# A change to a kernel

A Trainium2 kernel in Tile. Each change is traced through the code before it is run; then its result is given, and at the end why.

## The inputs

The reference program's inputs, by name, type and shape:

~~~text
L0_attn_hidden_states: float32 [4, 256, 256]
L0_attn_w_qkv: float32 [768, 256]
L0_attn_q_norm_w: float32 [256]
L0_attn_k_norm_w: float32 [256]
L0_attn_w_o: float32 [256, 256]
L0_ffn_w_up_q: int32 [1024, 256]
L0_ffn_w_up_scale: float32 [1024, 4]
L0_ffn_b_up: float32 [1024]
L0_ffn_w_up_lora_a: float32 [256, 16]
L0_ffn_w_up_lora_b: float32 [16, 1024]
L0_ffn_w_down_q: int32 [256, 1024]
L0_ffn_w_down_scale: float32 [256, 16]
L0_ffn_b_down: float32 [256]
L0_ffn_w_down_lora_a: float32 [1024, 16]
L0_ffn_w_down_lora_b: float32 [16, 256]
L1_attn_W_xproj: float32 [160, 256]
L1_attn_b_xproj: float32 [160]
L1_attn_W_dt: float32 [256, 128]
L1_attn_b_dt: float32 [256]
L1_attn_A_log: float32 [256, 16]
L1_ffn_ln1_w: float32 [256]
L1_ffn_ln2_w: float32 [256]
L1_ffn_Wq: float32 [256, 4096]
L1_ffn_Wk: float32 [256, 512]
L1_ffn_Wv: float32 [256, 512]
L1_ffn_Wo: float32 [4096, 256]
L1_ffn_Wr: float32 [256, 32]
L1_ffn_expert_bias: float32 [32]
L1_ffn_Wg: float32 [32, 256, 128]
L1_ffn_Wu: float32 [32, 256, 128]
L1_ffn_Wd: float32 [32, 128, 256]
L1_ffn_Wsg: float32 [256, 128]
L1_ffn_Wsu: float32 [256, 128]
L1_ffn_Wsd: float32 [128, 256]
~~~

## The kernel

This version passes the check below. Parts that the changes do not touch are left out, as marked.

~~~python
import math
from contextlib import ExitStack
import concourse.bass as bass
from concourse import mybir
from concourse.masks import make_identity
from concourse._compat import with_exitstack
F32 = mybir.dt.float32
I32 = mybir.dt.int32
BF16 = mybir.dt.bfloat16
AF = mybir.ActivationFunctionType
ALU = mybir.AluOpType
AX = mybir.AxisListType
SYNC = mybir.DependencyInfo(mybir.DependencyClass.Sync, mybir.DependencyReason.DATA)
P = 128
B = 4
S = 256
D = 256
ORDER = mybir.DependencyInfo(mybir.DependencyClass.NoSync, mybir.DependencyReason.SCHED_ONLY)
NT = B * S // P
BIG = 1e30
NH0 = 16
HD0 = 16
FF = 1024
DR = 128
NS = 16
NH = 32
KVH = 4
HD = 128
NE = 32
TOPK = 8
CAP = B * S
FEWEST = B * S * TOPK // P
TILES = FEWEST + NE - 1
EARLY = ((B - 1) * S * TOPK - NE * (P - 1)) // P
ROW = D + NE + 1
SUMS = 4
PAIRS = NH // 2
OPEN_AT = 26
@with_exitstack
def block_kernel(ctx: ExitStack, tc, out, a):
    nc = tc.nc
    V, A, G, T = nc.vector, nc.scalar, nc.gpsimd, nc.tensor
    const = ctx.enter_context(tc.tile_pool(name="const", bufs=1, side="left"))
    stat = ctx.enter_context(tc.tile_pool(name="stat", bufs=4, side="left"))
    l1w = ctx.enter_context(tc.tile_pool(name="l1w", bufs=1, side="left"))
    gen = ctx.enter_context(tc.tile_pool(name="gen", bufs=8, side="left"))
    dram = ctx.enter_context(tc.tile_pool(name="dram", bufs=1, space=bass.MemoryType.DRAM))
    psum = ctx.enter_context(tc.tile_pool(name="psum", bufs=2, space=bass.MemoryType.PSUM))
    def ps(name, tag="w"):
        return psum.tile([P, 512], F32, tag=tag, name=name, bufs=6 if tag == "w" else 2)
    def g2(name, dtype=F32):
        return gen.tile([P, 512], dtype, tag="g2", name=name)
    def halves(t):
        return t.rearrange("p (t d) -> p t d", t=2)
    def load(pool, src, shape, name, dtype=F32, bufs=None):
        t = pool.tile(shape, dtype, tag=name, name=name, bufs=bufs)
        nc.sync.dma_start(out=t, in_=src)
        return t
    A.preload_act_table_set("natural_log_exp_and_others")
    x = const.tile([P, NT, D], F32, tag="x", name="x")
    x_dram = a["x"].rearrange("(t p) d -> p t d", p=P)
    def load_x(b):
        nc.sync.dma_start(out=x[:, 2 * b : 2 * b + 2, :], in_=x_dram[:, 2 * b : 2 * b + 2, :])
    load_x(0)
    early = ExitStack()
    l0w = early.enter_context(tc.tile_pool(name="l0w", bufs=1, side="right"))
    wqkv = load(l0w, a["wqkvT"].rearrange("(c p) n -> p c n", p=P), [P, 2, 3 * D], "wqkv")
    rc0 = load(l0w, a["rope0c"].rearrange("p (t k d) -> p t k d", t=2, k=2), [P, 2, 2, HD0], "rc0")
    rs0 = load(l0w, a["rope0s"].rearrange("p (t k d) -> p t k d", t=2, k=2), [P, 2, 2, HD0], "rs0")
    qkw = load(l0w, a["qkw"].partition_broadcast(P), [P, 2 * D], "qkw")
    wo0 = l0w.tile([P, NH0 // 4, D], F32, tag="wo0", name="wo0")
    ident = const.tile([P, P], F32, tag="ident", name="ident")
    make_identity(nc, ident)
    masks = const.tile([P, 4 * P], F32, tag="masks", name="masks")
    G.memset(masks, 0.0)
    for c in (1, 3):
        G.affine_select(
            out=masks[:, c * P : (c + 1) * P], in_=masks[:, c * P : (c + 1) * P],
            pattern=[[-1, P]], compare_op=ALU.is_ge, fill=BIG, base=0, channel_multiplier=1,
        )
    G.affine_select(
        out=masks[:, 2 * P : 3 * P], in_=masks[:, 2 * P : 3 * P],
        pattern=[[1, P]], compare_op=ALU.is_gt, fill=BIG, base=0, channel_multiplier=-1,
    )
    mask_first = masks[:, P : 2 * P]
    mask_window = masks[:, 2 * P : 4 * P]
    mask_causal = masks[:, 0 : 2 * P]
    ones16 = const.tile([P, P], BF16, tag="ones16", name="ones16")
    before16 = const.tile([P, P], BF16, tag="before16", name="before16")
    G.memset(ones16, 1.0)
    G.memset(before16, 1.0)
    G.affine_select(
        out=before16, in_=before16, pattern=[[1, P]], compare_op=ALU.is_gt, fill=0.0,
        base=0, channel_multiplier=-1,
    )
    part = const.tile([P, 1], F32, tag="part", name="part")
    parti = const.tile([P, 1], I32, tag="parti", name="parti")
    G.iota(parti, pattern=[[0, 1]], base=0, channel_multiplier=1)
    G.tensor_copy(part, parti)
    enum = const.tile([P, NE], F32, tag="enum", name="enum")
    enumi = const.tile([P, NE], I32, tag="enumi", name="enumi")
    G.iota(enumi, pattern=[[1, NE]], base=0, channel_multiplier=0)
    G.tensor_copy(enum, enumi)
    base1 = const.tile([P, NE], F32, tag="base1", name="base1")
    V.tensor_scalar(base1, enum, float(CAP), 1.0, ALU.mult, ALU.add)
    ones_ne = const.tile([P, NE], F32, tag="ones_ne", name="ones_ne")
    V.memset(ones_ne, 1.0)
    chosen = const.tile([P, NE], F32, tag="chosen", name="chosen")
    V.memset(chosen, 0.0)
    slots = dram.tile([NE * CAP, ROW], F32, tag="slots", name="slots")
    sums = [dram.tile([CAP + P, D], F32, tag=f"sum{j}", name=f"sum{j}") for j in range(SUMS)]
    def rsqrt(ve, n, name):
        y = stat.tile([P, n], F32, tag=f"rsq_y{n}", name=f"{name}_y")
        t = stat.tile([P, n], F32, tag=f"rsq_t{n}", name=f"{name}_t")
        r = stat.tile([P, n], F32, tag=f"rsq_r{n}", name=f"{name}_r")
        A.activation(t, ve, AF.Ln)
        A.activation(y, t, AF.Exp, scale=-0.5)
        V.tensor_tensor(t, y, y, ALU.mult)
        V.tensor_tensor(t, t, ve, ALU.mult)
        V.tensor_scalar(t, t, -0.5, 1.5, ALU.mult, ALU.add)
        V.tensor_tensor(r, y, t, ALU.mult)
        return r
    def layer_norm(dst, src, name):
        st = stat.tile([P, 2, 6], F32, tag="ln_st", name=f"{name}_st")
        mv = stat.tile([P, 2, 2], F32, tag="ln_mv", name=f"{name}_mv")
        ve = stat.tile([P, 2], F32, tag="ln_ve", name=f"{name}_ve")
        for t in range(2):
# ... lines 128 to 135 left out
    def rms_scale(src, eps, name):
        ss = stat.tile([P, 2], F32, tag="rms_ss", name=f"{name}_ss")
        ve = stat.tile([P, 2], F32, tag="rms_ve", name=f"{name}_ve")
        junk = g2(f"{name}_junk")
        for t in range(2):
            A.activation(junk[:, 0:D], src[:, t, :], AF.Square, accum_out=ss[:, t : t + 1])
        V.tensor_scalar(ve, ss, 1.0 / D, eps, ALU.mult, ALU.add)
        return rsqrt(ve, 2, name)
    def transposed(src, name):
        pt = halves(ps(name))
        for t in range(2):
            for c in range(2):
                T.transpose(
                    pt[:, c, t * P : (t + 1) * P], src[:, t, c * P : (c + 1) * P], ident
                )
        return pt
    def rows(b):
        return x[:, 2 * b : 2 * b + 2, :]
    w_up = l0w.tile([P, 2, FF], F32, tag="w_up", name="w_up")
    w_dn = l0w.tile([P, FF // P, D], F32, tag="w_dn", name="w_dn")
    def dequantise(deq):
# ... lines 157 to 163 left out
        for c in range(2):
            for h in range(2):
                cols = slice(h * 512, (h + 1) * 512)
                q = deq.tile([P, 512], I32, tag=f"upq{c}_{h}", name=f"upq{c}_{h}")
                s = deq.tile([P, 512], F32, tag=f"ups{c}_{h}", name=f"ups{c}_{h}")
                nc.sync.dma_start(out=q, in_=a["upq"][c * P : (c + 1) * P, cols])
                for j in range(2):
                    nc.sync.dma_start(
                        out=s[j * 64 : (j + 1) * 64, :],
                        in_=a["ups"][2 * c + j, cols].partition_broadcast(64),
                    )
                parts.append((q, s))
        for k in range(4):
            q = halves(deq.tile([P, 512], I32, tag=f"dnq{k}", name=f"dnq{k}"))
            s = halves(deq.tile([P, 512], F32, tag=f"dns{k}", name=f"dns{k}"))
# ... lines 179 to 186 left out
        for c in range(2):
            for h in range(2):
                cols = slice(h * 512, (h + 1) * 512)
                q, s = parts[2 * c + h]
                V.scalar_tensor_tensor(s, q, -7.5, s, ALU.add, ALU.mult)
                pl = ps(f"lora_up{c}_{h}")
                T.matmul(pl, up_a[:, c * P : (c + 1) * P], up_b[:, cols], start=True, stop=True)
                V.tensor_tensor(w_up[:, c, cols], s, pl, ALU.add)
                yield
        for k in range(4):
# ... lines 197 to 199 left out
            for i in range(2):
                r = 2 * k + i
                T.matmul(pl[:, i, :], dn_a[:, r * P : (r + 1) * P], dn_b, start=True, stop=True)
            V.tensor_tensor(w_dn[:, 2 * k : 2 * k + 2, :], s, pl, ALU.add)
            yield
    l0 = early.enter_context(tc.tile_pool(name="l0", bufs=1, side="right"))
    sets = []
    def l0_set(pool):
        i = len(sets)
        qpads = [pool.tile([P, NH0, 32], F32, tag=f"qpad{t}", name=f"qpad{i}_{t}") for t in range(2)]
        kpads = [pool.tile([P, NH0, 32], F32, tag=f"kpad{t}", name=f"kpad{i}_{t}") for t in range(2)]
        v = pool.tile([P, 2, NH0, 32], F32, tag="v", name=f"l0_v{i}")
        for pad in kpads:
            G.memset(pad, -1.0)
        for pad in qpads:
            G.memset(pad, 0.0)
        G.memset(v, 0.0)
        G.memset(v[:, :, :, HD0 : HD0 + 1], 1.0)
        sets.append({"pool": pool, "qpads": qpads, "kpads": kpads, "v": v})
    def l0_project(b, seq):
        xn = halves(g2(f"l0_xn{b}"))
        layer_norm(xn, rows(b), f"l0_ln{b}")
        yield
        pT = transposed(xn, f"l0_pT{b}")
        xT = halves(g2(f"l0_xT{b}"))
        A.copy(xT, pT)
        kept = sets[min(b, 1)]
        pool, qpads, kpads, v_sb = kept["pool"], kept["qpads"], kept["kpads"], kept["v"]
        qT = pool.tile([P, NH0 // 4, S], F32, tag="qkT", name=f"l0_qT{b}", bufs=2)
        kT = pool.tile([P, NH0 // 4, S], F32, tag="qkT", name=f"l0_kT{b}", bufs=2)
        def products(t):
            tok = slice(t * P, (t + 1) * P)
            pqk = ps(f"l0_pqk{b}_{t}")
            pv = ps(f"l0_pv{b}_{t}")[:, :D]
            for c in range(2):
                T.matmul(pqk, xT[:, c, tok], wqkv[:, c, 0 : 2 * D], start=c == 0, stop=c == 1)
            for c in range(2):
                T.matmul(pv, xT[:, c, tok], wqkv[:, c, 2 * D :], start=c == 0, stop=c == 1)
            A.copy(v_sb[:, t, :, 0:HD0], pv.rearrange("p (h d) -> p h d", h=NH0))
            return pqk, rms_scale(halves(pqk), 1e-6, f"l0_rms{b}_{t}")
        def rotate(t, pqk, r):
            qn = g2(f"l0_qn{b}_{t}").rearrange("p (k h d) -> p k h d", k=2, h=NH0)
            qf = qn.rearrange("p k h d -> p k (h d)")
            for k in range(2):
                V.scalar_tensor_tensor(
                    qf[:, k, :], pqk[:, k * D : (k + 1) * D], r[:, k : k + 1],
                    qkw[:, k * D : (k + 1) * D], ALU.mult, ALU.mult,
                )
            t1 = g2(f"l0_t1{b}_{t}").rearrange("p (k h d) -> p k h d", k=2, h=NH0)
            t2 = g2(f"l0_t2{b}_{t}").rearrange("p (k h d) -> p k h d", k=2, h=NH0)
            half = HD0 // 2
            def table(tab, lo, n):
                return tab[:, t, :, lo : lo + n].unsqueeze(2).to_broadcast([P, 2, NH0, n])
            V.tensor_tensor(t1, qn, table(rc0, 0, HD0), ALU.mult)
            V.tensor_tensor(t2[:, :, :, 0:half], qn[:, :, :, half:], table(rs0, 0, half), ALU.mult)
            V.tensor_tensor(
                t2[:, :, :, half:], qn[:, :, :, 0:half], table(rs0, half, half), ALU.mult
            )
            for k, pad in ((0, qpads[t]), (1, kpads[t])):
                G.tensor_tensor(pad[:, :, 0:HD0], t1[:, k], t2[:, k], ALU.add)
        def turn_both(t):
            tok = slice(t * P, (t + 1) * P)
            turn_heads(qT[:, :, tok], qpads[t], f"l0_ptr{b}_{t}_0", V.tensor_copy)
            turn_heads(kT[:, :, tok], kpads[t], f"l0_ptr{b}_{t}_1", A.copy)
        yield
        p0 = products(0)
        yield
        rotate(0, *p0)
        p1 = products(1)
        yield
        rotate(1, *p1)
        yield
        turn_both(0)
        yield
        turn_both(1)
        yield
        seq.update(qT=qT, kT=kT, v=v_sb, pads=qpads)
    def turn_heads(dst, pad, name, copy):
        ptr = ps(name).rearrange("p (j t) -> p j t", j=4)
        src = pad.rearrange("p (j h) d -> p j (h d)", j=4)
        for j in range(4):
            T.transpose(ptr[:, j, :], src[:, j, :], ident)
        copy(dst, ptr)
    def l0_pair(u):
        return [(2 * u + i, 32 * ((2 * u + i) % 4)) for i in range(2)], u // 2
    def l0_lowest(b, u, seq):
        pair, j = l0_pair(u)
        qT, kT = seq["qT"], seq["kT"]
        scs = [ps(f"l0_sc{b}_{h}") for h, _ in pair]
        for q, cols in ((0, slice(0, P)), (1, slice(P, 3 * P))):
            for (h, r0), sc in zip(pair, scs):
                rows_ = slice(r0, r0 + HD0)
                T.matmul(
                    sc[:, cols], qT[rows_, j, q * P : (q + 1) * P],
                    kT[rows_, j, 0 : cols.stop - cols.start], start=True, stop=True,
                )
        for (h, _), sc in zip(pair, scs):
            junk = l0.tile([P, 3 * P], F32, tag="junk", name=f"l0_junk{b}_{h}", bufs=1)
            for t, cols, mask in ((0, slice(0, P), mask_first), (1, slice(P, 3 * P), mask_window)):
                V.tensor_tensor_reduce(
                    junk[:, cols], sc[:, cols], mask, 1.0, 3.0e38,
                    ALU.add, ALU.min, seq["pads"][t][:, h, HD0 : HD0 + 1],
                )
    def l0_softmax(b, u, seq):
        pair, j = l0_pair(u)
        qT, kT = seq["qT"], seq["kT"]
        scs = [ps(f"l0_sT{b}_{h}") for h, _ in pair]
        for k, cols in ((0, slice(0, 3, 2)), (1, slice(1, 2))):
            for (h, r0), sc in zip(pair, scs):
                rows_ = slice(r0, r0 + HD0 + 1)
                T.matmul(
                    sc.rearrange("p (c q) -> p c q", c=4)[:, cols, :],
                    kT[rows_, j, k * P : (k + 1) * P], qT[rows_, j, k * P :],
                    start=True, stop=True,
                )
        pr = l0.tile([P, 6, P], F32, tag="pr", name=f"l0_pr{b}_{u}", bufs=3)
        for i, sc in enumerate(scs):
            A.activation(
                pr[:, i::2, :], sc[:, 0 : 3 * P].rearrange("p (c q) -> p c q", c=3),
                AF.Exp, scale=-1.0,
            )
        G.affine_select(
            out=pr[:, 0:4, :], in_=pr[:, 0:4, :], pattern=[[0, 4], [1, P]],
            compare_op=ALU.is_ge, fill=0.0, base=0, channel_multiplier=-1,
        )
        G.affine_select(
            out=pr[:, 4:6, :], in_=pr[:, 4:6, :], pattern=[[0, 2], [-1, P]],
            compare_op=ALU.is_gt, fill=0.0, base=0, channel_multiplier=1,
        )
        return pr
    def l0_values(b, u, seq, pr):
        pair, j = l0_pair(u)
        av, v_sb = seq["av"], seq["v"]
        for k in range(2):
            for i, (h, r0) in enumerate(pair):
                T.matmul(
                    av[r0 : r0 + 32, j % 2, k * P :], v_sb[:, k, h, :],
                    pr[:, i::4, :] if k == 0 else pr[:, 2 + i, :],
                    start=k == 0, stop=k == 1, skip_group_check=True,
                )
    def l0_divide(b, j2, seq):
        o, oT = g2(f"l0_o{b}_{j2}"), g2(f"l0_oT{b}_{j2}")
        A.copy(o, seq["av"].rearrange("p j q -> p (j q)"))
        den = ps(f"l0_den{b}_{j2}")
        T.matmul(den, spread, o, start=True, stop=True)
        V.reciprocal(oT, den)
        V.tensor_tensor(oT, oT, o, ALU.mult)
        seq[j2] = halves(oT)
    def l0_close(b, seq):
        po = halves(ps(f"l0_po{b}"))
        for t in range(2):
            for j in range(4):
                T.matmul(
                    po[:, t, :], seq[j // 2][:, j % 2, t * P : (t + 1) * P], wo0[:, j, :],
                    start=j == 0, stop=j == 3,
                )
        V.tensor_tensor(rows(b), rows(b), po, ALU.add)
    def l0_attention(b):
        seq = {}
        yield from l0_project(b, seq)
        for u in range(NH0 // 2):
            l0_lowest(b, u, seq)
            yield
        for t in range(2):
            turn_heads(
                seq["qT"][:, :, t * P : (t + 1) * P], seq["pads"][t], f"l0_ptr{b}_{t}_2",
                V.tensor_copy if t == 0 else A.copy,
            )
        prs = {}
        for u in range(NH0 // 2 + 2):
            if u < NH0 // 2:
                prs[u] = l0_softmax(b, u, seq)
            if u >= 2:
                i = u - 2
                if i % 4 == 0:
                    seq["av"] = halves(ps(f"l0_av{b}_{i // 4}", "acc"))
                l0_values(b, i, seq, prs.pop(i))
                if i % 4 == 3:
                    l0_divide(b, i // 4, seq)
            yield
        l0_close(b, seq)
    def feed_forward(b):
        xn = halves(g2(f"ff_xn{b}"))
        layer_norm(xn, rows(b), f"ff_ln{b}")
        yield
        pT = transposed(xn, f"ff_pT{b}")
        xT = halves(g2(f"ff_xT{b}"))
        A.copy(xT, pT)
        G.tensor_tensor(rows(b), rows(b), b_dn.unsqueeze(1).to_broadcast([P, 2, D]), ALU.add)
        yield
        NF = FF // P
        hTs = {}
        for f2 in range(NF // 2 + 1):
            if f2 < NF // 2:
                pu = halves(ps(f"ff_pu{b}_{f2}"))
                hT = halves(l0.tile([P, 2 * S], F32, tag="hT", name=f"ff_hT{b}_{f2}", bufs=2))
                for i in range(2):
                    f = 2 * f2 + i
                    for c in range(2):
                        T.matmul(
                            pu[:, i, :], w_up[:, c, f * P : (f + 1) * P], xT[:, c, :],
                            start=c == 0, stop=c == 1,
                        )
# ... lines 403 to 408 left out
            if f2 > 0:
                for i in range(2):
                    f = 2 * f2 - 2 + i
                    for t in range(2):
                        T.matmul(
                            pd[:, t, :], hTs[f2 - 1][:, i, t * P : (t + 1) * P], w_dn[:, f, :],
                            start=f == 0 and t == 0, stop=f == NF - 1 and t == 1,
                            skip_group_check=True,
                        )
            yield
        V.tensor_tensor(rows(b), rows(b), pd, ALU.add)
    def scan(b):
# ... lines 421 to 436 left out
        bc = sw.tile([96, S], BF16, tag="bc", name=f"sm_bc{b}", bufs=2)
# ... lines 438 to 444 left out
        dt = halves(sw.tile([P, 2 * S], F32, tag="dt", name=f"sm_dt{b}"))
        u = halves(sw.tile([P, 2 * S], F32, tag="u", name=f"sm_u{b}"))
# ... lines 447 to 449 left out
        for c in range(2):
            T.matmul(pd[:, c, :], wdt[:, c * P : (c + 1) * P], dr, start=True, stop=True)
        for c in range(2):
            A.activation(z[:, c, :], pd[:, c, :], AF.Identity, bias=bdt[:, c : c + 1])
# ... lines 454 to 464 left out
        y = sw.tile([P, 2, S], F32, tag="y", name=f"sm_y{b}")
        for n in range(NS):
            pbc = halves(ps(f"sm_pbc{b}_{n}"))
            for i in range(2):
                k = i * NS + n
                T.matmul(
                    pbc[:, i, :], sel[:, k : k + 1].to_broadcast([96, P]), bc,
                    start=True, stop=True,
                )
            da = decays[n % 3]
# ... lines 475 to 478 left out
            w = sw.tile([P, 2, S], F32, tag="w", name=f"sm_w{b}_{n}")
            V.tensor_tensor(w, u, pbc[:, 0:1, :].to_broadcast([P, 2, S]), ALU.mult)
            hs = sw.tile([P, 2, S], F32, tag="hs", name=f"sm_h{b}_{n}")
            V.tensor_tensor_scan(
# ... lines 483 to 485 left out
            hc = y if n == 0 else sw.tile([P, 2, S], F32, tag="hc", name=f"sm_hc{b}_{n}", bufs=2)
            V.tensor_tensor(hc, hs, pbc[:, 1:2, :].to_broadcast([P, 2, S]), ALU.mult)
            if n > 0:
                G.tensor_tensor(y, y, hc, ALU.add)
            yield
        yield
        py = halves(ps(f"sm_py{b}"))
        for t in range(2):
            for c in range(2):
                T.transpose(
                    py[:, t, c * P : (c + 1) * P], y[:, c, t * P : (t + 1) * P], ident
                )
        V.tensor_tensor(rows(b), rows(b), py, ALU.add)
    def rope(src, which, name):
        n = src.shape[1]
        cos = rope1[:, 2 * which, :]
        sin = rope1[:, 2 * which + 1, :]
        t1 = halves(l1.tile([P, 2 * S], F32, tag="t", name=f"{name}_t1", bufs=3))[:, :n, :]
        t2 = halves(l1.tile([P, 2 * S], F32, tag="t", name=f"{name}_t2", bufs=3))[:, :n, :]
        dst = l1.tile([P, n, S], F32, tag=f"rot{n}", name=f"{name}_rot", bufs=2)
        V.tensor_tensor(t1, src, cos.unsqueeze(1).to_broadcast([P, n, S]), ALU.mult)
        for lo, hi in ((0, 64), (64, 0)):
            V.tensor_tensor(
                t2[lo : lo + 64], src[hi : hi + 64],
                sin[hi : hi + 64].unsqueeze(1).to_broadcast([64, n, S]), ALU.mult,
            )
        G.tensor_tensor(dst, t1, t2, ALU.add)
        return dst
    def open1(b):
        xn = l1.tile([P, 2, D], F32, tag="xn", name=f"at_xn{b}", bufs=2)
# ... lines 516 to 522 left out
        hT = l1.tile([P, 2, S], F32, tag="hT", name=f"at_hT{b}", bufs=2)
# ... lines 524 to 526 left out
        v_sb = l1.tile([P, 2, KVH * HD], F32, tag="v", name=f"at_v{b}", bufs=2)
# ... lines 528 to 536 left out
    def keys(b, g, hT):
        pk = ps(f"at_pk{b}_{g}")[:, :S].unsqueeze(1)
        for c in range(2):
            T.matmul(
                pk[:, 0, :], wk[:, c, g * HD : (g + 1) * HD], hT[:, c, :],
                start=c == 0, stop=c == 1,
            )
        return rope(pk, 1, f"at_k{b}_{g}")
    wq_dram = a["Wq"].rearrange("(c p) n -> p c n", p=P)
    wo_dram = a["Wo"].rearrange("(h p) n -> p h n", p=P)
    def queries(b, h0, hT):
        wq = l1.tile([P, 2, 2 * HD], F32, tag="wq", name=f"at_wq{b}_{h0}", bufs=3)
        nc.sync.dma_start(out=wq, in_=wq_dram[:, :, h0 * HD : (h0 + 2) * HD])
        pq = halves(ps(f"at_pq{b}_{h0}"))
        for i in range(2):
            for c in range(2):
                T.matmul(
                    pq[:, i, :], wq[:, c, i * HD : (i + 1) * HD], hT[:, c, :],
                    start=c == 0, stop=c == 1,
                )
        return rope(pq, 0, f"at_q{b}_{h0}")
    def outputs(b, h0):
        wo = l1.tile([P, 2, D], F32, tag="wo", name=f"at_wo{b}_{h0}", bufs=4)
        nc.sync.dma_start(out=wo, in_=wo_dram[:, h0 : h0 + 2, :])
        return wo
    scaled = []
    def softmax1(b, h0, qT, kT):
        nm = f"{b}_{h0}"
        low = stat.tile([P, 4], F32, tag="at_low", name=f"at_low{nm}")
        den = stat.tile([P, 4], F32, tag="at_den", name=f"at_den{nm}")
        rden = stat.tile([P, 4], F32, tag="at_rden", name=f"at_rden{nm}")
        prs = []
        spans = ((0, slice(0, P), mask_first), (1, slice(P, 3 * P), mask_causal))
        for i in range(2):
            sc = ps(f"at_sc{nm}_{i}")
            T.matmul(sc[:, 0:P], qT[:, i, 0:P], kT[:, 0, 0:P], start=True, stop=True)
            T.matmul(sc[:, P : 3 * P], qT[:, i, P:S], kT[:, 0, :], start=True, stop=True)
            pr = l1.tile([P, 3 * P], F32, tag="pr", name=f"at_pr{nm}_{i}", bufs=5)
            for t, cols, mask in spans:
                k = 2 * i + t
                V.tensor_tensor_reduce(
                    pr[:, cols], sc[:, cols], mask, 1.0, 3.0e38,
                    ALU.add, ALU.min, low[:, k : k + 1],
                )
                A.activation(
                    pr[:, cols], pr[:, cols], AF.Exp, scale=-1.0,
                    bias=low[:, k : k + 1], accum_out=den[:, k : k + 1],
                )
            prs.append(pr)
        V.reciprocal(rden, den)
        for i in range(2):
            for t, cols, _ in spans:
                k = 2 * i + t
                if t == 0:
                    scaled.append(G.tensor_scalar(
                        prs[i][:, cols], prs[i][:, cols], rden[:, k : k + 1], None, ALU.mult
                    ).ins)
                else:
                    A.activation(
                        prs[i][:, cols], prs[i][:, cols], AF.Copy, scale=rden[:, k : k + 1]
                    )
        return prs
    def flip1(b, h0, prs):
# ... lines 600 to 602 left out
        for i in range(2):
            for t in range(2):
                T.transpose(
                    pa[:, i, t * P : (t + 1) * P], prs[i][:, t * P : (t + 1) * P], ident
                )
        for i in range(2):
            T.transpose(pb[:, i, :], prs[i][:, 2 * P :], ident)
        pT0 = l1.tile([P, 2, S], F32, tag="pT0", name=f"at_pT0{nm}", bufs=2)
        pT1 = l1.tile([P, 2, P], F32, tag="pT1", name=f"at_pT1{nm}", bufs=2)
# ... lines 612 to 614 left out
    def values1(b, h0, v_sb, pT):
        nm, g = f"{b}_{h0}", h0 // (NH // KVH)
        cols = slice(g * HD, (g + 1) * HD)
        pav = halves(ps(f"at_pav{nm}"))
        T.matmul(pav, v_sb[:, 0, cols], pT[0], start=True, stop=False)
        T.matmul(pav[:, :, P:], v_sb[:, 1, cols], pT[1], start=False, stop=True)
        oT = l1.tile([P, 2, S], F32, tag="oT", name=f"at_oT{nm}", bufs=2)
        A.copy(oT, pav)
        return oT
    def project1(h0, po, oT, wo):
        for i in range(2):
            for t in range(2):
                T.matmul(
                    po[:, t, :], oT[:, i, t * P : (t + 1) * P], wo[:, i, :],
                    start=h0 + i == 0 and t == 0, stop=h0 + i == NH - 1 and t == 1,
                    skip_group_check=True,
                )
    zero = l1w.tile([P, ROW], F32, tag="zero", name="zero")
    G.memset(zero, 0.0)
    def zeros():
        fills = [slots[e * CAP : (e + 1) * CAP, :] for e in range(NE)]
        fills += [t[:, :] for t in sums]
        for dst in fills:
            n = dst.shape[0] // P
            nc.sync.dma_start(
                out=dst.rearrange("(p k) d -> p k d", k=n),
                in_=zero[:, 0 : dst.shape[1]].unsqueeze(1).to_broadcast([P, n, dst.shape[1]]),
            )
            yield
    def close1(b, xn, po):
# ... lines 645 to 647 left out
        row = l1w.tile([P, 2, ROW], F32, tag="row", name=f"mo_row{b}", bufs=2)
# ... lines 649 to 655 left out
        yield
        yield from route(b, row)
    def plan(nm, n, early):
        def small(name, n=NE, dtype=F32):
            return end[0].tile([P, n], dtype, tag=f"plan_{name}", name=f"{nm}_{name}", bufs=1)
        c16 = stat.tile([P, NE], BF16, tag="mo_chosen16", name=f"{nm}_c16", bufs=1)
        V.tensor_copy(c16, chosen)
        pc = ps(f"{nm}_pc")[:, 0:NE]
        T.matmul(pc, ones16, c16, start=True, stop=True)
        yield
        count, tiles, cum, junk = small("count"), small("tiles"), small("cum"), small("junk")
        ti = small("ti", dtype=I32)
        ex, one = small("ex", 1), small("one")
# ... lines 669 to 679 left out
        yield
        V.tensor_scalar(junk, cum, part, None, ALU.is_le)
        V.tensor_reduce(ex, junk, AX.X, ALU.add)
        V.tensor_scalar(one, enum, ex, None, ALU.is_equal)
        yield
        V.tensor_tensor(cum, cum, tiles, ALU.subtract)
        if early:
            V.tensor_scalar(taken, cum, -1.0, float(EARLY), ALU.mult, ALU.add)
            V.tensor_scalar(taken, taken, 0.0, None, ALU.max)
            V.tensor_tensor(taken, taken, tiles, ALU.min)
        else:
            V.tensor_tensor(cum, cum, taken, ALU.subtract)
        yield
        V.tensor_tensor(junk, one, cum, ALU.mult)
        V.tensor_reduce(j, junk, AX.X, ALU.add)
        V.tensor_tensor(j, part, j, ALU.subtract)
        V.tensor_scalar(j, j, float(P), None, ALU.mult)
# ... lines 697 to 700 left out
        else:
            live = small("live", 1)
            V.tensor_tensor(junk, one, count, ALU.mult)
            V.tensor_reduce(used, junk, AX.X, ALU.add)
            V.tensor_scalar(live, ex, float(NE) - 0.5, None, ALU.is_lt)
            V.tensor_tensor(vals[:, 1:2], ex, live, ALU.mult)
# ... lines 707 to 712 left out
        for q in range(rows_of):
            T.matmul(
                pv[:, q, :], vals[:, q : q + 1].to_broadcast([P, P]), ident[:, 0:n],
                start=True, stop=True,
            )
        yield
        which = end[0].tile([P, n], F32, tag=f"{nm}_which", name=f"{nm}_which", bufs=1)
        V.tensor_copy(which, pv[:, 1, :])
        regs = end[0].tile([1, 2, n], I32, tag=f"{nm}_regs", name=f"{nm}_regs", bufs=1)
# ... lines 722 to 727 left out
        arm = end[0].tile([1, 1], I32, tag="arm", name="arm", bufs=1)
        V.tensor_scalar(arm, total[0:1], float(EARLY - FEWEST), None, ALU.add)
        yield
        lo = end[0].tile([P, n], F32, tag="lo", name="lo", bufs=1)
        hi = end[0].tile([P, n], F32, tag="hi", name="hi", bufs=1)
# ... lines 733 to 737 left out
    taken = stat.tile([P, NE], F32, tag="taken", name="taken", bufs=1)
    LATE = -(-(TILES - EARLY) // 4) * 4
    tables, end = [], []
    scatters = []
    def route(b, row):
        nm = f"mo{b}"
        def small(name, shape=(P, 2, NE), dtype=F32):
            return stat.tile(list(shape), dtype, tag=f"mo_{name}", name=f"{nm}_{name}", bufs=1)
        pl = ps(f"{nm}_pl")[:, 0 : 2 * NE].rearrange("p (t e) -> p t e", t=2)
        for t in range(2):
            tok = slice((2 * b + t) * P, (2 * b + t + 1) * P)
            for c in range(2):
                T.matmul(pl[:, t, :], tT[:, c, tok], wr[:, c, :], start=c == 0, stop=c == 1)
        score, biased, left = small("score"), small("biased"), small("left")
        mask, mask16 = small("mask"), small("mask16", dtype=BF16)
        chosen16 = small("chosen16", (P, NE), BF16)
        wt, slot = row[:, :, D : D + NE], small("slot")
# ... lines 755 to 758 left out
        V.reciprocal(score, score)
        V.tensor_tensor(biased, score, eb.unsqueeze(1).to_broadcast([P, 2, NE]), ALU.add)
        for t in range(2):
            V.max(top[:, t, :], biased[:, t, :])
            V.match_replace(left[:, t, :], top[:, t, :], biased[:, t, :], -3.0e38)
        V.tensor_tensor(mask, left, biased, ALU.not_equal)
        V.tensor_copy(mask16, mask)
        V.tensor_copy(chosen16, chosen)
        V.tensor_tensor(wt, mask, score, ALU.mult)
        V.tensor_reduce(tot, wt, AX.X, ALU.add)
        V.reciprocal(rtot, tot)
        V.tensor_tensor(wt, wt, rtot.unsqueeze(2).to_broadcast([P, 2, NE]), ALU.mult)
        yield
        rank = ps(f"{nm}_rank")[:, 0 : 2 * NE].rearrange("p (t e) -> p t e", t=2)
        for t in range(2):
            T.matmul(rank[:, t, :], before16, mask16[:, t, :], start=True, stop=False)
            if t == 1:
                T.matmul(rank[:, t, :], ones16, mask16[:, 0, :], start=False, stop=False)
            T.matmul(rank[:, t, :], ones16, chosen16, start=False, stop=True)
        for t in range(2):
            V.tensor_tensor(chosen, chosen, mask[:, t, :], ALU.add)
        V.tensor_tensor(slot, rank, base1.unsqueeze(1).to_broadcast([P, 2, NE]), ALU.add)
        V.tensor_tensor(slot, slot, mask, ALU.mult)
        at = small("at", (P, 2, TOPK), I32)
        for t in range(2):
            V.max(tops[:, t, :], slot[:, t, :])
            V.tensor_scalar(at[:, t, :], tops[:, t, :], -1.0, None, ALU.add)
            V.tensor_scalar(
                row.bitcast(I32)[:, t, D + NE :], part, float((2 * b + t) * P), None, ALU.add
            )
        if b == B - 2:
            for _ in plan("early", EARLY, True):
                pass
        for t in range(2):
            for k in range(TOPK):
                inst = G.indirect_dma_start(
                    out=slots, out_offset=bass.IndirectOffsetOnAxis(ap=at[:, t, k : k + 1], axis=0),
                    in_=row[:, t, :], in_offset=None,
                ).ins
# ... lines 798 to 801 left out
                tc.add_manual_dep(inst, scaled[-1].name, ORDER, reason="spreads the transfers")
# ... lines 803 to 808 left out
        for _ in open1(0):
# ... lines 810 to 841 left out
    def chain(*streams):
        for s in streams:
            yield from s
    def timed(stream, *pieces):
        marks = [lo + (hi - lo) * i / n for lo, hi, n in pieces for i in range(n)]
        return [stream, marks, 0, False]
    def play(must, may=()):
        live = [e for e in (*must, *may) if not e[3]]
        while any(e in live for e in must):
            one = min(live, key=lambda e: e[1][min(e[2], len(e[1]) - 1)])
            one[2] += 1
            if next(one[0], live) is live:
                live.remove(one)
                one[3] = True
    b_up = load(l0w, a["bup"], [P, FF // P], "b_up")
    b_dn = load(l0w, a["bdn"].partition_broadcast(P), [P, D], "b_dn")
    spread = l0.tile([P, 4, 32], F32, tag="spread", name="spread")
    for r in range(4):
        G.tensor_copy(
            spread[:, r, :], ident[:, 32 * r + HD0 : 32 * r + HD0 + 1].to_broadcast([P, 32])
        )
    spread = spread.rearrange("p r c -> p (r c)")
    G.memset(wo0, 0.0)
    for r in range(4):
        nc.sync.dma_start(
            out=wo0[32 * r : 32 * r + HD0], in_=a["woT"].rearrange("(j r d) n -> r d j n", r=4, d=HD0)[r]
        )
    tT = const.tile([P, 2, B * S], F32, tag="tT", name="tT")
    for b in range(1, B):
        load_x(b)
    wx = l1w.tile([P, 2, DR + 96], F32, tag="wx", name="wx")
    bx2 = l1w.tile([96, 1], F32, tag="bx2", name="bx2")
    sel = l1w.tile([96, 2 * NS], BF16, tag="sel", name="sel")
    na = l1w.tile([P, 2, NS], F32, tag="na", name="na")
    decays = [
        l1w.tile([P, 2, S], F32, tag=f"decay{i}", name=f"decay{i}") for i in range(3)
    ]
    with tc.tile_pool(name="deq", bufs=1, side="left") as deq:
        l0_set(deq)
        l0_set(l0)
        first = l0_attention(0)
        ready = dequantise(deq)
        second = l0_attention(1)
        play(
            [timed(first, (0, 24, 27)), timed(ready, (1, 21, 10))],
            [timed(second, (12, 36, 27))],
        )
    wx_dram = a["wxT"].rearrange("(c p) n -> p c n", p=P)
# ... lines 890 to 907 left out
    for q in range(0, 96, 32):
        G.tensor_copy(sel[q : q + 32], ident[q : q + 32, q : q + 32])
    A.activation(na, alog, AF.Exp)
    V.tensor_scalar(na, na, -1.0, None, ALU.mult)
# ... lines 912 to 914 left out
    for c in range(2):
        T.matmul(
            pln2[:, c * P : (c + 1) * P], ln2c[:, c : c + 1].to_broadcast([P, P]), ident,
            start=True, stop=True,
        )
    ln2 = l1w.tile([P, D], F32, tag="ln2", name="ln2")
    A.copy(ln2, pln2)
    late = ExitStack()
    l1 = late.enter_context(tc.tile_pool(name="l1", bufs=2, side="left"))
    scans = ExitStack()
    sw = scans.enter_context(tc.tile_pool(name="ssm", bufs=1, side="left"))
    upper = {b: chain(feed_forward(b), scan(b)) for b in range(B)}
    heads = {1: second, 2: l0_attention(2), 3: l0_attention(3)}
    def drained(stream):
        for _ in stream:
            pass
    def sequence(b):
        for i in range(1, b + 1):
            drained(heads[i])
        yield from upper[b]
    def following(b):
        for i in range(1, b):
            drained(heads[i])
        yield from heads[b]
    def lower():
        pairs = attention()
        drained(after[0])
        for b in range(B):
            for i in range(PAIRS):
                if i == OPEN_AT // 2 and b + 1 < B:
                    drained(after[b + 1])
                if b == B - 1 and i == 0:
                    early.close()
                    scans.close()
                    wres = ctx.enter_context(tc.tile_pool(name="wres", bufs=1, side="right"))
                    end.append(ctx.enter_context(tc.tile_pool(name="end", bufs=1, side="right")))
                    end.append(ctx.enter_context(tc.tile_pool(name="rows", bufs=9, side="right")))
                    wgu.append(wres.tile([P, 2, NE, 2 * P], F32, tag="wgu", name="wgu"))
# ... lines 953 to 972 left out
    after = {b: sequence(b) for b in range(B)}
# ... lines 974 to 986 left out
    def shared():
        sgw, suw, sdw = shared_w
        acts = []
        for h in range(2):
            cols = slice(h * 512, (h + 1) * 512)
            pg, pu = ps(f"pg{h}"), ps(f"pu{h}")
            for c in range(2):
                T.matmul(pg, sgw[:, c, :], tT[:, c, cols], start=c == 0, stop=c == 1)
            for c in range(2):
                T.matmul(pu, suw[:, c, :], tT[:, c, cols], start=c == 0, stop=c == 1)
            act = g2(f"act_s{h}")
            A.activation(act, pg, AF.Silu)
# ... lines 999 to 1001 left out
        for t in range(0, NT, 2):
            pd = ps(f"pd{t}", "acc")
            for k in range(2):
                T.matmul(
                    halves(pd)[:, k, :],
                    acts[t // 4][:, ((t + k) % 4) * P : ((t + k) % 4 + 1) * P], sdw,
                    start=True, stop=True,
                )
            V.tensor_tensor(x[:, t : t + 2, :], x[:, t : t + 2, :], halves(pd), ALU.add)
            yield
    late.close()
    moe = ctx.enter_context(tc.tile_pool(name="moe", bufs=2, side="left", reuse_waits="tile"))
    first_row, weights = {}, {}
    homes, banks = {}, []
    def work(i, shape, name, tag, bufs, dtype=F32):
        if (tag, i % bufs) not in homes:
            homes[tag, i % bufs] = moe.tile(shape, dtype, tag=f"{tag}{i % bufs}", name=name, bufs=1)
        return homes[tag, i % bufs]
    def bank(i, name, which):
        if not banks:
            return ps(name, "acc" if which == 3 else "w")
        return banks[2 * which + i % 2]
    def table(i):
        return (tables[0], i) if i < EARLY else (tables[1], i - EARLY)
    def slots_in(i):
        if i % 4 == 0:
            (regs, *_), k0 = table(i)
            _, first = nc.values_load_multi_w_load_instructions(
                regs[0:1, 0, k0 : k0 + 4], engines=[mybir.EngineType.SP],
                min_val=0, max_val=(NE - 1) * CAP + CAP - P,
# ... lines 1032 to 1038 left out
            for k in range(4):
                first_row[i + k], weights[i + k] = first[k], off[k]
        if i < FEWEST:
            g = end[1].tile([P, ROW], F32, tag="xg", name=f"xg{i}", bufs=9)
# ... lines 1043 to 1047 left out
        for s in scatters[: (B - 1) * 2 * TOPK] if i < EARLY else scatters:
            tc.add_manual_dep(inst, s.name, SYNC, reason="reads rows that were scattered")
        return g
    def flip(i, g):
        pT = halves(bank(i, f"mx_pT{i}", 0)[:, 0 : 2 * P])
        for c in range(2):
            T.transpose(pT[:, c, :], g[:, c * P : (c + 1) * P], ident)
        xT = work(i, [P, 2, P], f"mx_xT{i}", "xT", 3, F32)
        A.copy(xT, pT)
        return xT
    def gate(i, xT):
        pgu = bank(i, f"mx_pgu{i}", 1)[:, 0 : 2 * P]
        for c in range(2):
            T.matmul(
                pgu, xT[:, c, :],
                wgu[0][:, c, :, :].rearrange("p e n -> p (e n)")[:, bass.ds(weights[i], 2 * P)],
                start=c == 0, stop=c == 1,
            )
        sg = work(i, [P, P], f"mx_sg{i}", "sg", 3, F32)
        A.activation(sg, pgu[:, 0:P], AF.Silu)
        return sg, pgu
    def weigh(i, g):
        (_, which, lo, hi, _), k = table(i)
        junk = work(i, [P, NE], f"mx_wj{i}", "wj", 2, F32)
        w = work(i, [P, 1], f"mx_w{i}", "w", 3, F32)
        V.scalar_tensor_tensor(
            junk, enum, which[:, k : k + 1], g[:, D : D + NE], ALU.is_equal, ALU.mult, accum_out=w
        )
        at = work(i, [P, 1], f"at{i}", "at", 16, I32)
        if i < EARLY:
            V.tensor_copy(at, g.bitcast(I32)[:, D + NE :])
        else:
            V.tensor_scalar(
                at, g.bitcast(I32)[:, D + NE :], lo[:, k : k + 1], hi[:, k : k + 1],
                ALU.max, ALU.min,
            )
        return w, at
    def activate(i, sg, pgu, w):
        act = work(i, [P, P], f"mx_act{i}", "ac", 3, F32)
        V.scalar_tensor_tensor(act, sg, w, pgu[:, P:], ALU.mult, ALU.mult)
        return act
    def turn(i, act):
        pa = bank(i, f"mx_pa{i}", 2)[:, 0:P]
        T.transpose(pa, act, ident)
        return pa
    def turned(i, pa):
        aT = work(i, [P, P], f"mx_aT{i}", "aT", 3, F32)
        A.copy(aT, pa)
        return aT
    def down(i, aT):
        po = bank(i, f"mx_po{i}", 3)[:, 0:D]
        T.matmul(
            po, aT, wd.rearrange("p e n -> p (e n)")[:, bass.ds(weights[i], D)],
            start=True, stop=True,
        )
        return po
    def slots_out(i, po, at):
        o = work(i, [P, D], f"mx_o{i}", "o", 5, F32)
        V.tensor_copy(o, po)
        G.indirect_dma_start(
            out=sums[i % SUMS], out_offset=bass.IndirectOffsetOnAxis(ap=at, axis=0),
            in_=o, in_offset=None, compute_op=ALU.add,
        )
    ahead = {i: slots_in(i) for i in range(8)}
    last = ExitStack()
    wd = last.enter_context(tc.tile_pool(name="downs", bufs=1, side="left")).tile(
# ... lines 1114 to 1162 left out
    ends = ctx.enter_context(tc.tile_pool(name="ends", bufs=4, side="left"))
    out_dram = out.rearrange("(t p) d -> p t d", p=P)
    for t in range(0, NT, 2):
        two = slice(t, t + 2)
        parts = ends.tile([P, SUMS, 2, D], F32, tag="parts", name=f"parts{t}")
# ... lines 1168 to 1175 left out
_OUTS = [((B, S, D), "float32")]
# ... lines 1177 to 1179 left out
    def angles(d, n):
        inv = f32(1.0) / f32(10000.0) ** (np.arange(0, d, 2, dtype=f32) / f32(d))
        return np.arange(n, dtype=f32)[:, None] * inv[None, :]
# ... lines 1183 to 1186 left out
    def by_token(t):
        t = np.stack([t * k0, t], 1).astype(f32)
        return np.ascontiguousarray(t.reshape(2, P, 2, HD0).transpose(1, 0, 2, 3)).reshape(P, -1)
# ... lines 1190 to 1195 left out
def kernel(**inputs):
# ... lines 1197 to 1202 left out
    def by_part(v):
        return v.reshape(-1, P).T
    def pairs(w):
        return w.reshape(NE // 2, 2, 2, P, P).transpose(0, 3, 1, 2, 4)
# ... lines 1207 to 1249 left out
    for name, v in host.items():
        v = _np.ascontiguousarray(v)
        arrays[f"in_{name}_dram"] = v
        args[name] = nc.dram_tensor(
            f"in_{name}_dram", v.shape, _mybir.dt.from_np(v.dtype), kind="ExternalInput"
        ).ap()
    shape, dtype = _OUTS[0]
    out = nc.dram_tensor(
# ... lines 1258 to 1264 left out
~~~

## The check

Each version is built for the chip and then run in the instruction-level simulator with its race detector on. The run must end, and the outputs must be finite and agree with the reference within bounds. A version can fail by a data race, a semaphore race, a deadlock, NaN or inf, wrong values, a read of memory that it has not written, or a refusal by the build. The simulator fills memory that was never written with NaN and refuses most reads of bytes that still belong to an earlier tile. Tile gives a tile its slot at its first write; tiles of one tag take their slots in the order in which the code first writes them, while other ready work may be reordered; a deadlock over slots is found when the kernel is built.

## Change 1, to the kernel above

~~~diff
--- before.py
+++ after.py
@@ -83,8 +83,11 @@
         pattern=[[1, P]], compare_op=ALU.is_gt, fill=BIG, base=0, channel_multiplier=-1,
     )
     mask_first = masks[:, P : 2 * P]
-    mask_window = masks[:, 2 * P : 4 * P]
     mask_causal = masks[:, 0 : 2 * P]
+    ident16 = const.tile([P, P], BF16, tag="ident16", name="ident16")
+    masks16 = const.tile([P, 3 * P], BF16, tag="masks16", name="masks16")
+    V.tensor_copy(ident16, ident)
+    V.tensor_copy(masks16, masks[:, P:])
     ones16 = const.tile([P, P], BF16, tag="ones16", name="ones16")
     before16 = const.tile([P, P], BF16, tag="before16", name="before16")
     G.memset(ones16, 1.0)
@@ -282,24 +285,37 @@
         copy(dst, ptr)
     def l0_pair(u):
         return [(2 * u + i, 32 * ((2 * u + i) % 4)) for i in range(2)], u // 2
-    def l0_lowest(b, u, seq):
-        pair, j = l0_pair(u)
+    def l0_lowest(b, j, seq):
         qT, kT = seq["qT"], seq["kT"]
-        scs = [ps(f"l0_sc{b}_{h}") for h, _ in pair]
-        for q, cols in ((0, slice(0, P)), (1, slice(P, 3 * P))):
-            for (h, r0), sc in zip(pair, scs):
-                rows_ = slice(r0, r0 + HD0)
-                T.matmul(
-                    sc[:, cols], qT[rows_, j, q * P : (q + 1) * P],
-                    kT[rows_, j, 0 : cols.stop - cols.start], start=True, stop=True,
-                )
-        for (h, _), sc in zip(pair, scs):
-            junk = l0.tile([P, 3 * P], F32, tag="junk", name=f"l0_junk{b}_{h}", bufs=1)
-            for t, cols, mask in ((0, slice(0, P), mask_first), (1, slice(P, 3 * P), mask_window)):
-                V.tensor_tensor_reduce(
-                    junk[:, cols], sc[:, cols], mask, 1.0, 3.0e38,
-                    ALU.add, ALU.min, seq["pads"][t][:, h, HD0 : HD0 + 1],
-                )
+        first = ps(f"l0_sc{b}_{j}").rearrange("p (h k) -> p h k", h=4)
+        second = [ps(f"l0_sc{b}_{j}_{i}").rearrange("p (h k) -> p h k", h=2) for i in range(2)]
+        T.matmul(
+            first, ident16, masks16[:, 0:P].unsqueeze(1).to_broadcast([P, 4, P]),
+            start=True, stop=False, skip_group_check=True,
+        )
+        for sc in second:
+            T.matmul(
+                sc, ident16, masks16[:, P:].unsqueeze(1).to_broadcast([P, 2, 2 * P]),
+                start=True, stop=False, skip_group_check=True,
+            )
+        for i in range(4):
+            r = slice(32 * i, 32 * i + HD0)
+            T.matmul(
+                first[:, i, :], qT[r, j, 0:P], kT[r, j, 0:P],
+                start=False, stop=True, skip_group_check=True,
+            )
+        for i in range(4):
+            r = slice(32 * i, 32 * i + HD0)
+            T.matmul(
+                second[i // 2][:, i % 2, :], qT[r, j, P:], kT[r, j, :],
+                start=False, stop=True, skip_group_check=True,
+            )
+        yield
+        for t, h, sc in ((0, 4 * j, first), (1, 4 * j, second[0]), (1, 4 * j + 2, second[1])):
+            V.tensor_reduce(
+                seq["pads"][t][:, h : h + sc.shape[1], HD0 : HD0 + 1], sc, AX.X, ALU.min
+            )
+        yield
     def l0_softmax(b, u, seq):
         pair, j = l0_pair(u)
         qT, kT = seq["qT"], seq["kT"]
@@ -357,9 +373,8 @@
     def l0_attention(b):
         seq = {}
         yield from l0_project(b, seq)
-        for u in range(NH0 // 2):
-            l0_lowest(b, u, seq)
-            yield
+        for j in range(NH0 // 4):
+            yield from l0_lowest(b, j, seq)
         for t in range(2):
             turn_heads(
                 seq["qT"][:, :, t * P : (t + 1) * P], seq["pads"][t], f"l0_ptr{b}_{t}_2",
~~~

### Trace

1. The diff, hunk by hunk.
- Hunk 1 drops `mask_window` and adds `ident16` [128, 128] bf16 and `masks16` [128, 384] bf16 in `const`, filled by two VectorE casts from `ident` and `masks[:, P:]`.
- Hunk 2 rewrites `l0_lowest` as a generator over `j` = 0..3. It takes three PSUM tiles of tag "w" (`first`, `second[0]`, `second[1]`), seeds each with an identity matmul of the mask, adds eight score matmuls with `start=False`, and replaces `tensor_tensor_reduce` and the `junk` tile by three `tensor_reduce` calls into `pads`.
- Hunk 3 calls it four times with `yield from`, in place of eight calls with one `yield` each.

2. New constants. Are they written before they are read? `make_identity(nc, ident)` and the three `affine_select` calls on `masks` stand above the copies, and Tile orders the GpSimd writes before the VectorE reads. `masks16[:, 0:P]` is old column block 1 (`mask_first`). `masks16[:, P:]` is blocks 2 and 3, 256 columns, the old `mask_window`. `1e30` fits bf16, which keeps the fp32 exponent range; rounding leaves it near 1e30, and 0 and 1 are exact. In the printed lines `mask_window` was used only in the old `l0_lowest`. SBUF gains 256 + 768 = 1024 bytes a partition on the left and loses `junk`, 1536 bytes, on the right, a net fall while `l0` is open.

3. Shapes of the seeds. `first` is [128, 4, 128] = 512 fp32, one bank. The moving operand is `masks16[:, 0:P]` broadcast to [128, 4, 128], also 512 columns. Each `second[i]` is [128, 2, 256] = 512, and its operand is [128, 2, 256]. Both operands are bf16 in SBUF and the output is fp32 in PSUM. The identity as the stationary operand gives out[p] = mask[p], so partition p is the query row, as in the old `ALU.add` of `mask`. Each limit of 512 columns is met exactly.

4. Accumulation. Do the `start=False` matmuls add or overwrite? The Trainium skill, "PSUM — Partial Sum Buffer", says a first matmul clears the written-bits of its bank and sets them on what it writes, and names an identity matmul as the way to seed a value other than zero. Each seed writes all 512 columns on all 128 partitions, so every bit is set. No later `start=True` lands in those three banks before the reduce. `first[:, i, :]` for i = 0..3 covers columns 0-127, 128-255, 256-383 and 384-511. `second[i // 2][:, i % 2, :]` covers columns 0-255 and 256-511 of each bank. Every column receives mask plus score once.

5. Indices. Old: u = 0 gave heads 0, 1 at rows 0, 32 with j = 0; u = 1 gave heads 2, 3 at rows 64, 96 with j = 0; u = 7 gave heads 14, 15 at rows 64, 96 with j = 3. New: head 4j + i sits at rows 32i..32i+15 of group j, the same map. For j = 0 the reduces write `pads[0][:, 0:4, 16]`, `pads[1][:, 0:2, 16]` and `pads[1][:, 2:4, 16]`. For j = 2 they write heads 8:12, 8:10, 10:12, and for j = 3 heads 12:16, 12:14, 14:16. `second[1]` holds i = 2, 3, which are heads 4j + 2 and 4j + 3, matching `h = 4 * j + 2`. The min over `AX.X` runs over keys; every query row has its diagonal unmasked, so the minimum is a finite score. The values agree with the old ones.

6. Yields and slots. Four trips of two yields give 8, the old count, so the `timed` marks keep their meaning. Three "w" tiles are now held over a yield, out of 6 slots. Could two streams deadlock? `play` interleaves `first`, `ready` and `second`; two attention streams inside `l0_lowest` would hold 6, and `ready` or `products` may ask for more. The marks offset the streams by 12: `first` is in `l0_lowest` at about steps 7-14 (marks 6-13), `second` at marks 18-25. At those times `first` is in `l0_softmax`, whose `scs` are written and read within one step. `dequantise` also reads `pl` in the step that writes it. Three held plus two transient stays within 6. The later interleaving lies in `lower` and lines 974 to 986, which are left out.

7. Row tiles and banks. Which part of the array does each score matmul use? `r = slice(32 * i, 32 * i + HD0)` has 16 rows starting at partition 0, 32, 64, 96. The Trainium skill, "TensorE: Matmul & The Clock Gate", says the row tile follows the operands' start partition, and that small-K matmuls sliced at 32i land in distinct row groups and run concurrently, starting about 4 ns apart. They start and end in program order, but they overlap in between. The old code gave each head its own bank: `scs = [ps(f"l0_sc{b}_{h}") for h, _ in pair]`, so rows 0 and 32 wrote different tiles, and both writes to one `sc` came from the same row tile.

8. The new code packs them. For j = 0, i = 0 writes `first[:, 0, :]` from row tile 0, and the next instruction on TensorE, i = 1, writes `first[:, 1, :]` from row tile 32. Both outputs have M = 128, so both cover all four quadrants of the same bank. i = 2 and i = 3 follow into that bank from rows 64 and 96. In the second loop, rows 0 and 32 share `second[0]`, and rows 64 and 96 share `second[1]`.

9. Does anything separate them? The column ranges are disjoint, so there is no data dependency between i = 0 and i = 1. Tile gives two TensorE instructions queue order only, and leaves writes from different row tiles into one bank to the author, who is to give each row tile its own PSUM tile. The PSUM page cited in step 4 says different row tiles may not access one bank at the same time, that software must synchronise them, and that a collision error was measured from 4 fp32 columns upward; these write 128 and 256. `skip_group_check=True` concerns the accumulation group and adds no wait. No `add_manual_dep` appears in `l0_lowest`, and no instruction stands between the four matmuls. The hazard is open on every trip, first at b = 0, j = 0.

10. Remaining accesses. The reduces read the banks after the matmuls, a cross-engine read that Tile guards with a semaphore. Each has one PSUM input and writes fp32 to SBUF. The removed `junk` carried only a slot wait between VectorE instructions. `l0_values` writes `av[r0 : r0 + 32]` with K = 128, which is column tiling on separate quadrants and is unchanged.

11. Weighing. Shapes, indices, written-bits and values hold, and the printed schedule shows no slot cycle. One fault is present on every schedule: back-to-back matmuls from row tiles 0, 32, 64 and 96 writing one bank with nothing but queue order. The arithmetic would be right if they ran one at a time, so wrong values are not expected first. A slot deadlock in the unprinted interleaving is only possible and ranks lower. The forecast is a PSUM bank conflict reported as a data race at `first[:, 1, :]` against `first[:, 0, :]` in the first `l0_lowest` call.

Verdict before the run: it fails with a data race (chance of passing: 17 in 100).

### Result

The version failed with a data race.

~~~text
PsumBankConflict: PSUM bank conflict (core 0): PE WRITE(l0_sc0_0_362) and the earlier PE WRITE(l0_sc0_0_362) both use PSUM bank 1, partitions 0-31, and nothing orders them: the earlier instruction is PE instruction #37 and engine PE is only synchronized with PE instructions through #26. PSUM collision: two Tensor Engine matmuls from different row tiles (stationary operands at SBUF partitions 0 and 32, tiling mode 32x128) write the same PSUM bank quadrant (partitions 0-127 and 0-127) without ordering. The PE array runs different row tiles of one tiling mode concurrently; on trn2 this is NRT error 1004 (PSUM_COLLISION) at 4 or more fp32 columns per matmul and silently wrong sums at 1-2 columns.
Prior Instruction I-368 :  PE Matmult out=[dt.float32@l0_sc0_0_362_set:[[512, 128], [1, 128]]] in=[dt.float32@l0_kT0_217_set:[[1024, 16], [1, 128]], dt.float32@l0_qT0_216_set:[[1024, 16], [1, 128]]] start_tensor_calc=False stop_tensor_calc=True tile_size=(32, 128) tile_position=(0, 0) 
Current Instruction I-369 :  PE Matmult out=[dt.float32@l0_sc0_0_362_set+128:[[512, 128], [1, 128]]] in=[dt.float32@l0_kT0_217_set+32768:[[1024, 16], [1, 128]], dt.float32@l0_qT0_216_set+32768:[[1024, 16], [1, 128]]] start_tensor_calc=False stop_tensor_calc=True tile_size=(32, 128) tile_position=(32, 0) 
~~~

## Trying a fix

Steps 7 to 9 found this: I-368 and I-369 are `first[:, 0, :]` and `first[:, 1, :]`, row tiles 0 and 32, both in PSUM bank 1 with queue order only; `second` repeats it. Each bank needs one row tile, so grouping by `i` across `j` keeps three banks.

~~~diff
--- before.py
+++ after.py
@@ -286,8 +286,8 @@
     def l0_pair(u):
         return [(2 * u + i, 32 * ((2 * u + i) % 4)) for i in range(2)], u // 2
-    def l0_lowest(b, j, seq):
+    def l0_lowest(b, i, seq):
         qT, kT = seq["qT"], seq["kT"]
-        first = ps(f"l0_sc{b}_{j}").rearrange("p (h k) -> p h k", h=4)
-        second = [ps(f"l0_sc{b}_{j}_{i}").rearrange("p (h k) -> p h k", h=2) for i in range(2)]
+        first = ps(f"l0_sc{b}_{i}").rearrange("p (h k) -> p h k", h=4)
+        second = [ps(f"l0_sc{b}_{i}_{g}").rearrange("p (h k) -> p h k", h=2) for g in range(2)]
         T.matmul(
             first, ident16, masks16[:, 0:P].unsqueeze(1).to_broadcast([P, 4, P]),
@@ -299,20 +299,20 @@
                 start=True, stop=False, skip_group_check=True,
             )
-        for i in range(4):
-            r = slice(32 * i, 32 * i + HD0)
+        r = slice(32 * i, 32 * i + HD0)
+        for j in range(4):
             T.matmul(
-                first[:, i, :], qT[r, j, 0:P], kT[r, j, 0:P],
+                first[:, j, :], qT[r, j, 0:P], kT[r, j, 0:P],
                 start=False, stop=True, skip_group_check=True,
             )
-        for i in range(4):
-            r = slice(32 * i, 32 * i + HD0)
+        for j in range(4):
             T.matmul(
-                second[i // 2][:, i % 2, :], qT[r, j, P:], kT[r, j, :],
+                second[j // 2][:, j % 2, :], qT[r, j, P:], kT[r, j, :],
                 start=False, stop=True, skip_group_check=True,
             )
         yield
-        for t, h, sc in ((0, 4 * j, first), (1, 4 * j, second[0]), (1, 4 * j + 2, second[1])):
+        for t, h, sc in ((0, i, first), (1, i, second[0]), (1, i + 8, second[1])):
             V.tensor_reduce(
-                seq["pads"][t][:, h : h + sc.shape[1], HD0 : HD0 + 1], sc, AX.X, ALU.min
+                seq["pads"][t][:, h : h + 4 * sc.shape[1] - 3 : 4, HD0 : HD0 + 1],
+                sc, AX.X, ALU.min,
             )
         yield
@@ -374,6 +374,6 @@
         seq = {}
         yield from l0_project(b, seq)
-        for j in range(NH0 // 4):
-            yield from l0_lowest(b, j, seq)
+        for i in range(4):
+            yield from l0_lowest(b, i, seq)
         for t in range(2):
             turn_heads(
~~~

Every score matmul of a trip now starts at partition 32i, so no bank receives score matmuls from two row tiles; reuse of a bank waits for its reduce. Heads i, i + 4, i + 8 and i + 12 fill it, and the stride of 4 stops by head 15. Counts stay at three tiles, eight score matmuls and two yields. The remaining risk is a slot deadlock or another conflict in left-out interleavings, which weighs less than the closed fault. Chance of passing: 85 in 100.

The patched version passed the check.

The run confirms that one row tile per seeded bank clears the conflict and that the outputs agree. It does not show that each strided minimum is the right one, because a shift common to all keys of a query and head cancels when `l0_divide` divides by the sum. The patched version was not run on a chip. The patch cures the fault and keeps the seeds and batched reductions, but gives up overlap between row tiles within a trip. "Each bank needs one row tile" is too strict: an explicit wait between row tiles would also serve. The `second` half was not tested alone.

## Why change 1 failed

The deciding rule, in the Trainium skill, "PSUM — Partial Sum Buffer": matmuls from different row tiles of one tiling mode may not write one bank quadrant unsynchronised, even at disjoint columns. On trn2 these widths raise status 1004. Before the change, `scs = [ps(f"l0_sc{b}_{h}") for h, _ in pair]` gave each head, so each row tile, its own bank. The full-array seed before a 32-row tile remains; the simulator pass settles nothing about that on a chip.

The trace in hindsight. Steps 7 to 9 decided it and hold.

Step 6 holds one false claim: "At those times `first` is in `l0_softmax`". The eight `l0_lowest` steps of `second` carry marks 18.2 to 24.4. `first` calls `l0_softmax` only up to mark 19.6, then runs `l0_values`, `l0_divide` (21.3) and `l0_close` (22.2). The printed `play` returns there, so `second` runs only five of those steps in it (to mark 21.8) and leaves holding the three "w" tiles of its third trip, which step 6 missed. Within that `play` the slot count still stays within 6.

Step 6 also left the later interleaving open, since `lower` is partly left out. The failing version was built and ran, so it had no slot deadlock, and the patched version, with the same three tiles and two yields a trip, passed too.

The patched version ran to the end with outputs that agree. The bf16 masks of step 2 and the seeded sums of step 4 feed only the minima, which cancel in the softmax, so the pass shows that the exponentials stayed in range and bears those two steps out only weakly. The head-to-bank map of step 5 was replaced by the patch, so its values were never run.

To carry over. When a change packs the outputs of several small-K matmuls into one PSUM tile, list each matmul's operand start partition beside its bank. Different row tiles of one tiling mode that write the same bank quadrant need separate banks, or a wait or an explicit drain between them, even at disjoint columns.
